# A change to a kernel

A Trainium2 kernel in Tile for eight cores. Each change is traced through the code before it is run; then its result is given, and at the end why.

## The inputs

From the reference program:

~~~python
kernel_name = 'mk_decoder_postln_d1_seqx_r4_d88e9d'
~~~

The reference program's inputs, by name, type and shape, before any split over the cores:

~~~text
x: bfloat16 [4, 512, 256]
ctx_1024: bfloat16 [4, 64, 256]
L0_attn_wq: bfloat16 [256, 256]
L0_attn_wk: bfloat16 [256, 256]
L0_attn_wv: bfloat16 [256, 256]
L0_attn_wo: bfloat16 [256, 256]
L0_xattn_wq: bfloat16 [256, 256]
L0_xattn_bq: bfloat16 [256]
L0_xattn_wk: bfloat16 [256, 256]
L0_xattn_bk: bfloat16 [256]
L0_xattn_wv: bfloat16 [256, 256]
L0_xattn_bv: bfloat16 [256]
L0_xattn_wo: bfloat16 [256, 256]
L0_xattn_bo: bfloat16 [256]
L0_ffn_router_w: bfloat16 [256, 8]
L0_ffn_router_b: bfloat16 [8]
L0_ffn_w1: bfloat16 [8, 256, 256]
L0_ffn_b1: bfloat16 [8, 256]
L0_ffn_w2: bfloat16 [8, 256, 256]
L0_ffn_b2: bfloat16 [8, 256]
~~~

## The kernel

This version passes the check below.

~~~python
import concourse.bass as bass
import concourse.tile as tile
from concourse import mybir
F32 = mybir.dt.float32
BF16 = mybir.dt.bfloat16
ALU = mybir.AluOpType
AF = mybir.ActivationFunctionType
AX = mybir.AxisListType
PSUM = bass.MemoryType.PSUM
NEG = -30000.0
PICKED = -1.0e30
def input_shard_spec():
    return {
        "x": (("core_a", "core_b"), None, None),
        "ctx_1024": (("core_a", "core_b"), None, None),
        "L0_attn_wq": ("hbm", None),
        "L0_attn_wk": ("hbm", None),
        "L0_attn_wv": ("hbm", None),
    }
def kernel(tc, ins, outs):
    nc = tc.nc
    out = outs[0]
    pid = nc.partition_id()
    half = pid % 2
    batch = pid // 2
    with (
        tc.tile_pool(name="const", bufs=1) as cpool,
        tc.tile_pool(name="wts", bufs=1) as wpool,
        tc.tile_pool(name="acts", bufs=1) as apool,
        tc.tile_pool(name="work", bufs=2) as work,
        tc.tile_pool(name="ps", bufs=3, space=PSUM) as ps,
        tc.tile_pool(name="pst", bufs=2, space=PSUM) as pst,
        tc.tile_pool(name="pso", bufs=1, space=PSUM) as pso,
    ):
        ident = cpool.tile([128, 128], BF16, name="ident")
        nc.gpsimd.memset(ident[:], 0.0)
        nc.gpsimd.affine_select(ident[:], ident[:], pattern=[[-1, 128]], compare_op=ALU.not_equal, fill=1.0, base=0, channel_multiplier=1)
        identf = cpool.tile([128, 128], F32, name="identf")
        nc.vector.tensor_copy(identf[:], ident[:])
        causal_r = cpool.tile([128, 128], BF16, name="causal_r")
        nc.gpsimd.memset(causal_r[:], 0.0)
        nc.gpsimd.affine_select(causal_r[:], causal_r[:], pattern=[[-1, 128]], compare_op=ALU.is_ge, fill=NEG, base=0, channel_multiplier=1)
        ones = cpool.tile([128, 512], BF16, name="ones")
        nc.vector.memset(ones[:], 1.0)
        nhalf = cpool.tile([128, 2], F32, name="nhalf")
        nc.vector.memset(nhalf[:], -0.5)
        gm = cpool.tile([128, 8], F32, name="gm")
        nc.gpsimd.memset(gm[:], 1.0)
        nc.gpsimd.affine_select(gm[:], gm[:], pattern=[[-16, 8]], compare_op=ALU.is_ge, fill=0.0, base=0, channel_multiplier=1)
        nc.gpsimd.affine_select(gm[:], gm[:], pattern=[[16, 8]], compare_op=ALU.is_ge, fill=0.0, base=15, channel_multiplier=-1)
        oh8 = cpool.tile([8, 8, 128], BF16, name="oh8")
        nc.gpsimd.memset(oh8[:], 0.0)
        nc.gpsimd.affine_select(oh8[:], oh8[:], pattern=[[-1, 8], [0, 128]], compare_op=ALU.not_equal, fill=1.0, base=0, channel_multiplier=1)
        oh16 = cpool.tile([16, 16, 64], BF16, name="oh16")
        nc.gpsimd.memset(oh16[:], 0.0)
        nc.gpsimd.affine_select(oh16[:], oh16[:], pattern=[[-1, 16], [0, 64]], compare_op=ALU.not_equal, fill=1.0, base=0, channel_multiplier=1)
        isz = cpool.tile([128, 1], F32, name="isz")
        x_bf = apool.tile([128, 4, 256], BF16, name="x_bf")
        nc.sync.dma_start(x_bf[:], ins["x"][0].rearrange("(t p) c -> p t c", p=128))
        w3 = wpool.tile([128, 3, 256], BF16, name="w3")
        for i, n in enumerate(("wq", "wk", "wv")):
            nc.scalar.dma_start(w3[:, i, :], ins["L0_attn_" + n][:, :])
        x_own = apool.tile([128, 2, 256], BF16, name="x_own")
        nc.sync.dma_start(x_own[:], ins["x"][0, bass.ds(half * 256, 256), :].rearrange("(t p) c -> p t c", p=128))
        wo = wpool.tile([128, 2, 256], BF16, name="wo")
        nc.sync.dma_start(wo[:], ins["L0_attn_wo"][:].rearrange("(t p) c -> p t c", p=128))
        xw = {}
        for n in ("wq", "wk", "wv", "wo"):
            xw[n] = wpool.tile([128, 2, 256], BF16, name="x" + n)
            nc.sync.dma_start(xw[n][:], ins["L0_xattn_" + n].rearrange("(t p) c -> p t c", p=128))
        ctx_bf = apool.tile([64, 256], BF16, name="ctx_bf")
        nc.sync.dma_start(ctx_bf[:], ins["ctx_1024"][0])
        bq = wpool.tile([128, 2], BF16, name="bq")
        bk = wpool.tile([128, 2], BF16, name="bk")
        nc.gpsimd.dma_start(bq[:], ins["L0_xattn_bq"][:].rearrange("(t p) -> p t", p=128))
        nc.gpsimd.dma_start(bk[:], ins["L0_xattn_bk"][:].rearrange("(t p) -> p t", p=128))
        bv = wpool.tile([1, 256], BF16, name="bv")
        bo = wpool.tile([1, 256], BF16, name="bo")
        nc.gpsimd.dma_start(bv[:], ins["L0_xattn_bv"][:].unsqueeze(0))
        nc.gpsimd.dma_start(bo[:], ins["L0_xattn_bo"][:].unsqueeze(0))
        rw = wpool.tile([128, 2, 8], BF16, name="rw")
        nc.gpsimd.dma_start(rw[:], ins["L0_ffn_router_w"][:].rearrange("(t p) e -> p t e", p=128))
        rb = wpool.tile([1, 8], BF16, name="rb")
        nc.gpsimd.dma_start(rb[:], ins["L0_ffn_router_b"][:].unsqueeze(0))
        b1 = wpool.tile([128, 8, 2], BF16, name="b1")
        nc.gpsimd.dma_start(b1[:], ins["L0_ffn_b1"][:].rearrange("e (t p) -> p e t", p=128))
        b2 = wpool.tile([8, 256], BF16, name="b2")
        nc.gpsimd.dma_start(b2[:], ins["L0_ffn_b2"][:, :])
        w1 = wpool.tile([128, 8, 2, 256], BF16, name="w1")
        w2 = wpool.tile([128, 8, 2, 256], BF16, name="w2")
        nc.sync.dma_start(w1[:], ins["L0_ffn_w1"][:].rearrange("e (t p) h -> p e t h", p=128))
        nc.sync.dma_start(w2[:], ins["L0_ffn_w2"][:].rearrange("e (t p) h -> p e t h", p=128))
        def transpose_to(dst, srcs, p=128):
            pt = pst.tile([128, len(srcs), 128], BF16, name="pt", tag="pt")
            for i, s in enumerate(srcs):
                nc.tensor.transpose(pt[:, i, :p], s, ident[:p, :p])
            nc.any.tensor_copy(dst, pt[:, :, :p])
        xT = apool.tile([128, 2, 512], BF16, name="xT")
        for c in range(2):
            transpose_to(xT[:, c, :].rearrange("p (t k) -> p t k", t=4), [x_bf[:, t, c * 128:(c + 1) * 128] for t in range(4)])
        w3T = wpool.tile([128, 2, 3, 128], BF16, name="w3T")
        for c in range(2):
            transpose_to(w3T[:, c], [w3[:, i, c * 128:(c + 1) * 128] for i in range(3)])
        def wT(src, name):
            dst = wpool.tile([128, 2, 256], BF16, name=name)
            for c in range(2):
                transpose_to(dst[:, c, :].rearrange("p (t k) -> p t k", t=2), [src[:, t, c * 128:(c + 1) * 128] for t in range(2)])
            return dst
        q_pad = apool.tile([128, 4, 8, 32], BF16, name="q_pad")
        k_pad = apool.tile([128, 4, 8, 32], BF16, name="k_pad")
        v_aug = apool.tile([128, 4, 8, 17], BF16, name="v_aug")
        nc.gpsimd.memset(q_pad[:], 0.0)
        nc.gpsimd.memset(k_pad[:], 0.0)
        nc.gpsimd.memset(v_aug[:], 1.0)
        for t in range(4):
            pq = ps.tile([128, 512], F32, name="pq", tag="ps")
            for c in range(2):
                nc.tensor.matmul(pq[:, :384], xT[:, c, t * 128:(t + 1) * 128], w3T[:, c].rearrange("p a b -> p (a b)"), start=(c == 0), stop=(c == 1))
            y = work.tile([128, 24, 16], BF16, name="y")
            a = work.tile([128, 24, 16], F32, name="a")
            nc.scalar.activation(a[:].rearrange("p a b -> p (a b)"), pq[:, :384], AF.Abs)
            nc.scalar.activation(y[:].rearrange("p a b -> p (a b)"), pq[:, :384], AF.Copy)
            m1 = work.tile([128, 24], F32, name="m1")
            nc.vector.tensor_reduce(m1[:], a[:], AX.X, ALU.max)
            a2 = work.tile([128, 24, 16], F32, name="a2")
            nc.vector.tensor_tensor(a2[:], a[:], m1[:].unsqueeze(2).to_broadcast([128, 24, 16]), ALU.is_lt)
            nc.vector.tensor_tensor(a2[:], a2[:], a[:], ALU.mult)
            m2 = work.tile([128, 24], F32, name="m2")
            nc.vector.tensor_reduce(m2[:], a2[:], AX.X, ALU.max)
            keep = work.tile([128, 24, 16], BF16, name="keep")
            nc.vector.tensor_tensor(keep[:], a[:], m2[:].unsqueeze(2).to_broadcast([128, 24, 16]), ALU.is_ge)
            nc.vector.tensor_tensor(q_pad[:, t, :, 0:16], y[:, 0:8], keep[:, 0:8], ALU.mult)
            nc.vector.tensor_tensor(k_pad[:, t, :, 0:16], y[:, 8:16], keep[:, 8:16], ALU.mult)
            nc.vector.tensor_tensor(v_aug[:, t, :, 0:16], y[:, 16:24], keep[:, 16:24], ALU.mult)
        qT = apool.tile([128, 2, 512], BF16, name="qT")
        kT = apool.tile([128, 2, 512], BF16, name="kT")
        for g in range(2):
            for (src, dst, sc) in ((q_pad, qT, 0.25), (k_pad, kT, 1.0)):
                pt = pst.tile([128, 4, 128], BF16, name="pt", tag="pt")
                for t in range(4):
                    nc.tensor.transpose(pt[:, t, :], src[:, t, 4 * g:4 * g + 4, :].rearrange("p a b -> p (a b)"), ident[:])
                nc.scalar.activation(dst[:, g, :].rearrange("p (t k) -> p t k", t=4), pt[:], AF.Copy, scale=sc)
        o_own = apool.tile([128, 4, 128], BF16, name="o_own")
        for t in range(4):
            W = 128 * (t + 1)
            po = pso.tile([128, 8, 16], F32, name="po", tag="po")
            den = work.tile([128, 8], F32, name="den")
            for h in range(8):
                g, j = h // 4, h % 4
                sl = slice(32 * j, 32 * j + 16)
                psc = ps.tile([128, 512], F32, name="psc", tag="ps")
                nc.tensor.matmul(psc[:, :W], qT[sl, g, t * 128:(t + 1) * 128], kT[sl, g, :W], start=True, stop=False)
                nc.tensor.matmul(psc[:, t * 128:W], ident[:], causal_r[:], start=False, stop=True)
                buf = work.tile([128, 512], F32, name="buf")
                nc.scalar.activation(buf[:, :W], psc[:, :W], AF.Copy)
                top = work.tile([128, 8, 8], F32, name="top")
                for r in range(8):
                    nc.vector.max(top[:, r, :], buf[:, :W])
                    nc.vector.match_replace(buf[:, :W], top[:, r, :], buf[:, :W], PICKED)
                nm = work.tile([128, 1], F32, name="nm")
                nc.vector.tensor_scalar(nm[:], top[:, 0, 0:1], -1.0, None, ALU.mult)
                p = work.tile([128, 512], BF16, name="p")
                nc.scalar.activation(p[:, :W], psc[:, :W], AF.Exp, bias=nm[:])
                pm = work.tile([128, 512], BF16, name="pm")
                nc.vector.scalar_tensor_tensor(pm[:, :W], buf[:, :W], PICKED * 0.5, p[:, :W], ALU.is_lt, ALU.mult, accum_out=den[:, h:h + 1])
                pt = pst.tile([128, 4, 128], BF16, name="pt", tag="pt")
                for c in range(t + 1):
                    nc.tensor.transpose(pt[:, c, :], pm[:, c * 128:(c + 1) * 128], ident[:])
                pmT = work.tile([128, 4, 128], BF16, name="pmT")
                nc.scalar.activation(pmT[:, :t + 1], pt[:, :t + 1], AF.Copy)
                for c in range(t + 1):
                    nc.tensor.matmul(po[:, h, :], pmT[:, c, :], v_aug[:, c, h, 0:16], start=(c == 0), stop=(c == t))
            rden = work.tile([128, 8], F32, name="rden")
            nc.vector.reciprocal(rden[:], den[:])
            nc.vector.tensor_tensor(o_own[:, t, :].rearrange("p (h d) -> p h d", h=8), po[:], rden[:].unsqueeze(2).to_broadcast([128, 8, 16]), ALU.mult)
        oT_own = apool.tile([128, 512], BF16, name="oT_own")
        transpose_to(oT_own[:].rearrange("p (t k) -> p t k", t=4), [o_own[:, t, :] for t in range(4)])
        oT_all = apool.tile([128, 8, 512], BF16, name="oT_all")
        with tc.collective(replica_groups=[list(range(8))], shared_outs=[oT_all[:]], sems=1) as cc:
            inc = cc.remote_dma_broadcast_einops(oT_all[:], oT_own[:], remote_sem=cc.sems[0], repeat="R p f -> S p R f")
            cc.wait_inc(cc.sems[0], inc, acquire=[oT_all[:]])
        oT = apool.tile([128, 2, 256], BF16, name="oT")
        nc.vector.tensor_copy(
            oT[:].unsqueeze(1).unsqueeze(3),
            oT_all[:].rearrange("p (b s) (h t) -> p b s h t", b=4, h=2)[:, bass.ds(batch, 1), :, bass.ds(half, 1), :],
        )
        def layernorm(y, dst, dst_bf=None):
            st = work.tile([128, 6], F32, name="st")
            mv = work.tile([128, 2], F32, name="mv")
            nc.vector.bn_stats(st[:], y)
            nc.vector.bn_aggr(mv[:], st[:])
            rs = work.tile([128, 1], F32, name="rs")
            nc.gpsimd.tensor_scalar(rs[:], mv[:, 1:2], 1e-5, 1.0, ALU.add, ALU.mult)
            nc.gpsimd.tensor_tensor(rs[:], rs[:], nhalf[:, 0:1], ALU.pow)
            nc.vector.tensor_scalar(dst, y, mv[:, 0:1], rs[:], ALU.subtract, ALU.mult)
        woT = wT(wo, "woT")
        x1 = apool.tile([128, 2, 256], F32, name="x1")
        x1b = apool.tile([128, 2, 256], BF16, name="x1b")
        for t in range(2):
            pa = ps.tile([128, 512], F32, name="pa", tag="ps")
            for c in range(2):
                nc.tensor.matmul(pa[:, :256], oT[:, c, t * 128:(t + 1) * 128], woT[:, c, :], start=(c == 0), stop=(c == 1))
            y1 = work.tile([128, 256], F32, name="y1")
            nc.vector.tensor_tensor(y1[:], pa[:, :256], x_own[:, t, :], ALU.add)
            layernorm(y1[:], x1[:, t, :])
            nc.scalar.activation(x1b[:, t, :], x1[:, t, :], AF.Copy)
        x1T = apool.tile([128, 2, 256], BF16, name="x1T")
        for c in range(2):
            transpose_to(x1T[:, c, :].rearrange("p (t k) -> p t k", t=2), [x1b[:, t, c * 128:(c + 1) * 128] for t in range(2)])
        xwT = {n: wT(xw[n], "xT" + n) for n in ("wq", "wk", "wv", "wo")}
        ctxT = apool.tile([128, 2, 64], BF16, name="ctxT")
        transpose_to(ctxT[:], [ctx_bf[:, c * 128:(c + 1) * 128] for c in range(2)], p=64)
        bqf = wpool.tile([128, 2], F32, name="bqf")
        bkf = wpool.tile([128, 2], F32, name="bkf")
        nc.vector.tensor_copy(bqf[:], bq[:])
        nc.vector.tensor_scalar(bkf[:], bk[:], 0.25, None, ALU.mult)
        kbd = apool.tile([128, 2, 8, 64], BF16, name="kbd")
        for d in range(2):
            pk = ps.tile([128, 512], F32, name="pk", tag="ps")
            for c in range(2):
                nc.tensor.matmul(pk[:, :64], xwT["wk"][:, c, d * 128:(d + 1) * 128], ctxT[:, c, :], start=(c == 0), stop=(c == 1))
            k2 = work.tile([128, 64], F32, name="k2")
            nc.scalar.activation(k2[:], pk[:, :64], AF.Identity, bias=bkf[:, d:d + 1], scale=0.25)
            for h in range(8):
                nc.vector.tensor_scalar(kbd[:, d, h, :], k2[:], gm[:, h:h + 1], None, ALU.mult)
        vbd = apool.tile([128, 8, 2, 17], BF16, name="vbd")
        nc.gpsimd.memset(vbd[:], 0.0)
        nc.gpsimd.memset(vbd[0:64, :, 0, 16:17], 1.0)
        nc.gpsimd.memset(vbd[64:128, :, 1, 16:17], 1.0)
        pv = ps.tile([128, 512], F32, name="pv", tag="ps")
        for i in range(2):
            sl = slice(64 * i, 64 * i + 64)
            for c in range(2):
                nc.tensor.matmul(pv[sl, :256], ctxT[:, c, :], xwT["wv"][:, c, :], start=(c == 0), stop=False)
            nc.tensor.matmul(pv[sl, :256], ones[0:1, 0:64], bv[:], start=False, stop=True)
        for i in range(2):
            sl = slice(64 * i, 64 * i + 64)
            nc.vector.tensor_copy(vbd[sl, :, i, 0:16], pv[sl, :256].rearrange("p (a b d) -> p a b d", b=2, d=16)[:, :, i, :])
        q2T = apool.tile([128, 2, 256], BF16, name="q2T")
        for d in range(2):
            pq = ps.tile([128, 512], F32, name="pq", tag="ps")
            for c in range(2):
                nc.tensor.matmul(pq[:, :256], xwT["wq"][:, c, d * 128:(d + 1) * 128], x1T[:, c, :], start=(c == 0), stop=(c == 1))
            nc.scalar.activation(q2T[:, d, :], pq[:, :256], AF.Identity, bias=bqf[:, d:d + 1])
        m2T = apool.tile([16, 256], BF16, name="m2T")
        for t in range(2):
            mx = work.tile([128, 16], F32, name="mx")
            for d in range(2):
                psr = ps.tile([128, 512], F32, name="psr", tag="ps")
                nc.tensor.matmul(psr[:], q2T[:, d, t * 128:(t + 1) * 128], kbd[:, d].rearrange("p a b -> p (a b)"), start=True, stop=True)
                nc.vector.tensor_reduce(mx[:, 8 * d:8 * d + 8], psr[:].rearrange("p (a b) -> p a b", a=8), AX.X, ALU.max)
            mb = work.tile([128, 16], BF16, name="mb")
            nc.vector.tensor_scalar(mb[:], mx[:], -1.0, None, ALU.mult)
            pt = pst.tile([128, 4, 128], BF16, name="pt", tag="pt")
            nc.tensor.transpose(pt[:16, 0, :], mb[:], ident[:])
            nc.vector.tensor_copy(m2T[:, t * 128:(t + 1) * 128], pt[:16, 0, :])
        p2 = apool.tile([128, 8, 256], BF16, name="p2")
        for pr in range(8):
            d = pr // 4
            psc = ps.tile([128, 512], F32, name="psc", tag="ps")
            nc.tensor.matmul(psc[:, :256], kbd[:, d, 2 * (pr % 4):2 * (pr % 4) + 2, :].rearrange("p a b -> p (a b)"), q2T[:, d, :], start=True, stop=False)
            nc.tensor.matmul(psc[:, :256], oh16[:, 2 * pr:2 * pr + 2, :].rearrange("p a b -> p (a b)"), m2T[:], start=False, stop=True)
            nc.scalar.activation(p2[:, pr, :], psc[:, :256], AF.Exp)
        o2 = apool.tile([128, 2, 256], BF16, name="o2")
        for t in range(2):
            po2 = ps.tile([128, 16, 17], F32, name="po2", tag="ps")
            for pr in range(8):
                nc.tensor.matmul(po2[:, 2 * pr:2 * pr + 2, :].rearrange("p a b -> p (a b)"), p2[:, pr, t * 128:(t + 1) * 128], vbd[:, pr].rearrange("p a b -> p (a b)"), start=True, stop=True)
            rd = work.tile([128, 16], F32, name="rd")
            nc.vector.reciprocal(rd[:], po2[:, :, 16])
            nc.vector.tensor_tensor(o2[:, t, :].rearrange("p (h d) -> p h d", h=16), po2[:, :, 0:16], rd[:].unsqueeze(2).to_broadcast([128, 16, 16]), ALU.mult)
        o2T = apool.tile([128, 2, 256], BF16, name="o2T")
        for c in range(2):
            transpose_to(o2T[:, c, :].rearrange("p (t k) -> p t k", t=2), [o2[:, t, c * 128:(c + 1) * 128] for t in range(2)])
        x2 = apool.tile([128, 2, 256], F32, name="x2")
        for t in range(2):
            pa = ps.tile([128, 512], F32, name="pa", tag="ps")
            for c in range(2):
                nc.tensor.matmul(pa[:, :256], o2T[:, c, t * 128:(t + 1) * 128], xwT["wo"][:, c, :], start=(c == 0), stop=False)
            nc.tensor.matmul(pa[:, :256], ones[0:1, 0:128], bo[:], start=False, stop=True)
            y1 = work.tile([128, 256], F32, name="y1")
            nc.vector.tensor_tensor(y1[:], pa[:, :256], x1[:, t, :], ALU.add)
            layernorm(y1[:], x2[:, t, :])
        x2Tf = apool.tile([128, 2, 256], F32, name="x2Tf")
        x2T = apool.tile([128, 2, 256], BF16, name="x2T")
        for c in range(2):
            ptf = ps.tile([128, 512], F32, name="ptf", tag="ps")
            for t in range(2):
                nc.tensor.transpose(ptf[:, t * 128:(t + 1) * 128], x2[:, t, c * 128:(c + 1) * 128], identf[:])
            nc.vector.tensor_copy(x2Tf[:, c, :], ptf[:, :256])
            nc.scalar.activation(x2T[:, c, :], ptf[:, :256], AF.Copy)
        rwf = wpool.tile([128, 2, 8], F32, name="rwf")
        nc.vector.tensor_copy(rwf[:], rw[:])
        rbf = wpool.tile([1, 8], F32, name="rbf")
        nc.vector.tensor_copy(rbf[:], rb[:])
        onef = cpool.tile([128, 128], F32, name="onef")
        nc.vector.memset(onef[:], 1.0)
        wm = apool.tile([128, 2, 8], F32, name="wm")
        psum_s = pso.tile([8, 2], F32, name="psum_s", tag="sums")
        oh = {}
        for t in range(2):
            pl = ps.tile([128, 512], F32, name="pl", tag="ps")
            for c in range(2):
                nc.tensor.matmul(pl[:, :8], x2Tf[:, c, t * 128:(t + 1) * 128], rwf[:, c, :], start=(c == 0), stop=False)
            nc.tensor.matmul(pl[:, :8], onef[0:1, :], rbf[:], start=False, stop=True)
            lg = work.tile([128, 8], F32, name="lg")
            nc.vector.tensor_copy(lg[:], pl[:, :8])
            t8 = work.tile([128, 8], F32, name="t8")
            nc.vector.max(t8[:], lg[:])
            e2 = work.tile([128, 1], F32, name="e2")
            df = work.tile([128, 1], F32, name="df")
            nc.vector.tensor_tensor(df[:], t8[:, 1:2], t8[:, 0:1], ALU.subtract)
            nc.scalar.activation(e2[:], df[:], AF.Exp)
            g1 = work.tile([128, 1], F32, name="g1")
            nc.vector.tensor_scalar(g1[:], e2[:], 1.0, None, ALU.add)
            nc.vector.reciprocal(g1[:], g1[:])
            g2 = work.tile([128, 1], F32, name="g2")
            nc.vector.tensor_tensor(g2[:], g1[:], e2[:], ALU.mult)
            oh[t, 0] = apool.tile([128, 8], F32, name=f"oh{t}0")
            oh[t, 1] = apool.tile([128, 8], F32, name=f"oh{t}1")
            nc.vector.tensor_scalar(oh[t, 0][:], lg[:], t8[:, 0:1], g1[:], ALU.is_equal, ALU.mult)
            nc.vector.tensor_scalar(oh[t, 1][:], lg[:], t8[:, 1:2], g2[:], ALU.is_equal, ALU.mult)
            nc.vector.tensor_tensor(wm[:, t, :], oh[t, 0][:], oh[t, 1][:], ALU.add)
        for i in range(2):
            for t in range(2):
                nc.tensor.matmul(psum_s[:, i:i + 1], oh[t, i][:], onef[:, 0:1], start=(t == 0), stop=(t == 1))
        sums = apool.tile([8, 2], F32, name="sums")
        nc.vector.tensor_copy(sums[:], psum_s[:])
        all_sums = apool.tile([8, 8, 2], F32, name="all_sums")
        with tc.collective(replica_groups=[list(range(8))], shared_outs=[all_sums[:]], sems=1) as cc:
            inc = cc.remote_dma_broadcast_einops(all_sums[:], sums[:], remote_sem=cc.sems[0], repeat="R p f -> S p R f")
            cc.wait_inc(cc.sems[0], inc, acquire=[all_sums[:]])
        tot = apool.tile([8, 2], F32, name="tot")
        nc.vector.tensor_reduce(tot[:], all_sums[:].rearrange("p r i -> p i r"), AX.X, ALU.add)
        rank_row = nc.inline_tensor(__import__("numpy").array([[1.0] * 8] + [[0.0] * 8] * 7, dtype="float32"), name="is_rank0")
        flag = apool.tile([8, 1], F32, name="flag")
        nc.sync.dma_start(flag[:], rank_row[bass.ds(pid, 1), :].rearrange("a p -> p a"))
        nc.vector.tensor_scalar(tot[:], tot[:], flag[:], None, ALU.mult)
        nc.vector.tensor_tensor(wm[0:8, 0, 0:2], wm[0:8, 0, 0:2], tot[:], ALU.add)
        wmb = apool.tile([128, 2, 8], BF16, name="wmb")
        nc.vector.tensor_scalar(wmb[:], wm[:], 320.0, None, ALU.min)
        wmT = apool.tile([8, 256], BF16, name="wmT")
        pt = pst.tile([128, 4, 128], BF16, name="pt", tag="pt")
        for t in range(2):
            nc.tensor.transpose(pt[:8, t, :], wmb[:, t, :], ident[:])
        nc.vector.tensor_copy(wmT[:].rearrange("p (t k) -> p t k", t=2), pt[:8, 0:2, :])
        b1f = wpool.tile([128, 8, 2], F32, name="b1f")
        nc.vector.tensor_copy(b1f[:], b1[:])
        hm = apool.tile([128, 8, 2, 256], BF16, name="hm")
        for e in range(8):
            pb = ps.tile([128, 512], F32, name="pb", tag="ps")
            nc.tensor.matmul(pb[:, :256], oh8[:, e, :], wmT[:], start=True, stop=True)
            wb = work.tile([128, 256], BF16, name="wb")
            nc.scalar.activation(wb[:], pb[:, :256], AF.Copy)
            xin = work.tile([128, 2, 256], BF16, name="xin")
            nc.vector.tensor_tensor(xin[:], x2T[:], wb[:].unsqueeze(1).to_broadcast([128, 2, 256]), ALU.mult)
            ph = ps.tile([128, 2, 256], F32, name="ph", tag="ps")
            for hc in range(2):
                for c in range(2):
                    nc.tensor.matmul(ph[:, hc, :], w1[:, e, c, hc * 128:(hc + 1) * 128], xin[:, c, :], start=(c == 0), stop=(c == 1))
            hh = work.tile([128, 2, 256], BF16, name="hh")
            for hc in range(2):
                nc.scalar.activation(hh[:, hc, :], ph[:, hc, :], AF.Gelu, bias=b1f[:, e, hc:hc + 1])
            nc.vector.tensor_tensor(hm[:, e], hh[:], wb[:].unsqueeze(1).to_broadcast([128, 2, 256]), ALU.mult)
        fin = apool.tile([128, 2, 256], BF16, name="fin")
        for t in range(2):
            pf = ps.tile([128, 512], F32, name="pf", tag="ps")
            tk = slice(t * 128, (t + 1) * 128)
            for e in range(8):
                for hc in range(2):
                    nc.tensor.matmul(pf[:, :256], hm[:, e, hc, tk], w2[:, e, hc, :], start=(e == 0 and hc == 0), stop=False)
            nc.tensor.matmul(pf[:, :256], wmT[:, tk], b2[:], start=False, stop=True)
            y1 = work.tile([128, 256], F32, name="y1")
            nc.vector.tensor_tensor(y1[:], pf[:, :256], x2[:, t, :], ALU.add)
            layernorm(y1[:], fin[:, t, :])
        every = apool.tile([128, 8, 512], BF16, name="every")
        with tc.collective(replica_groups=[list(range(8))], shared_outs=[every[:]], sems=1) as cc:
            inc = cc.remote_dma_broadcast_einops(every[:], fin[:].rearrange("p t c -> p (t c)"), remote_sem=cc.sems[0], repeat="R p f -> S p R f")
            cc.wait_inc(cc.sems[0], inc, acquire=[every[:]])
        ov = out[:].rearrange("b (s t p) c -> p (b s) t c", p=128, t=2)
        ev = every[:].rearrange("p r (t c) -> p r t c", t=2)
        for i in range(4):
            eng = (nc.sync, nc.scalar)[i % 2]
            eng.dma_start(ov[:, 2 * i:2 * i + 2], ev[:, 2 * i:2 * i + 2])
~~~

## The check

Each version is built for the chip and then run in the instruction-level simulator with its race detector on. The run must end, and the outputs must be finite and agree with the reference within bounds. A version can fail by a data race, a semaphore race, a deadlock, NaN or inf, wrong values, a read of memory that it has not written, or a refusal by the build. The simulator fills memory that was never written with NaN and refuses most reads of bytes that still belong to an earlier tile. Tile gives a tile its slot at its first write; tiles of one tag take their slots in the order in which the code first writes them, while other ready work may be reordered; a deadlock over slots is found when the kernel is built.

## Change 1, to the kernel above

~~~diff
--- before.py
+++ after.py
@@ -1,3 +1,5 @@
+import ml_dtypes
+import numpy as np
 import concourse.bass as bass
 import concourse.tile as tile
 from concourse import mybir
@@ -17,6 +19,42 @@
         "L0_attn_wk": ("hbm", None),
         "L0_attn_wv": ("hbm", None),
     }
+C_ID, C_CT, C_M1, C_M2, C_TRI, C_IOTA, C_RA, C_MB, C_MC, C_SB, C_SC, C_TROW = (
+    0, 128, 256, 384, 512, 640, 768, 774, 779, 797, 809, 817)
+C_N = 817 + 512
+def _constants():
+    k = np.arange(128)[:, None]
+    q = np.arange(128)[None, :]
+    cb = np.zeros((128, C_N), np.float32)
+    cb[:, C_ID:C_ID + 128] = k == q
+    cb[:, C_CT:C_CT + 128] = np.where(k > q, NEG, 0.0)
+    lt = (k < q).astype(np.float32)
+    cb[:, C_M1:C_M1 + 128] = np.where(k == q, -1024.0, 1.0 - lt)
+    cb[:, C_M2:C_M2 + 128] = np.where(k == q, -1024.0, lt)
+    cb[:, C_TRI:C_TRI + 128] = lt
+    cb[:, C_IOTA:C_IOTA + 128] = q + 1
+    cb[:, C_RA:C_RA + 6] = [1, -1, 0, 1, 1, 0]
+    for j in range(4):
+        r = 32 * j + 16
+        cb[r, C_MB] = 4
+        cb[r + 1, C_MB] = 512
+        cb[r + 2, C_MB + 1 + j] = 4
+        for g in range(2):
+            cb[r, C_MC + 9 * g] = 4
+            cb[r + 1, C_MC + 9 * g] = 512
+            cb[r + 2, C_MC + 9 * g + 1 + 4 * g + j] = 4
+    cb[:12, C_SB:C_SB + 12] = lt[:12, :12]
+    cb[:8, C_SC:C_SC + 8] = lt[:8, :8]
+    cb[0, C_TROW:C_TROW + 512] = np.repeat(np.arange(4) * 128, 128)
+    cf = np.zeros((128, 512 + 128 + 16), np.float32)
+    cf[:, :512] = np.arange(512)
+    cf[:, 512:640] = np.eye(128)
+    cf[:, 640:656] = np.repeat(np.arange(4) * 128, 4)
+    qp = np.zeros((128, 4, 8, 32), np.float32)
+    qp[:, :, :, 16] = np.arange(128)[:, None, None]
+    qp[:, :, :, 17] = np.arange(4)[None, :, None]
+    qp[:, :, :, 18] = 1
+    return cb.astype(ml_dtypes.bfloat16), cf, qp.astype(ml_dtypes.bfloat16).reshape(128, 1024)
 def kernel(tc, ins, outs):
     nc = tc.nc
     out = outs[0]
@@ -28,18 +66,20 @@
         tc.tile_pool(name="wts", bufs=1) as wpool,
         tc.tile_pool(name="acts", bufs=1) as apool,
         tc.tile_pool(name="work", bufs=2) as work,
-        tc.tile_pool(name="ps", bufs=3, space=PSUM) as ps,
-        tc.tile_pool(name="pst", bufs=2, space=PSUM) as pst,
+        tc.tile_pool(name="ab", bufs=2, space=PSUM) as psab,
+        tc.tile_pool(name="ps", bufs=2, space=PSUM) as ps,
+        tc.tile_pool(name="pst", bufs=1, space=PSUM) as pst,
         tc.tile_pool(name="pso", bufs=1, space=PSUM) as pso,
     ):
-        ident = cpool.tile([128, 128], BF16, name="ident")
-        nc.gpsimd.memset(ident[:], 0.0)
-        nc.gpsimd.affine_select(ident[:], ident[:], pattern=[[-1, 128]], compare_op=ALU.not_equal, fill=1.0, base=0, channel_multiplier=1)
-        identf = cpool.tile([128, 128], F32, name="identf")
-        nc.vector.tensor_copy(identf[:], ident[:])
-        causal_r = cpool.tile([128, 128], BF16, name="causal_r")
-        nc.gpsimd.memset(causal_r[:], 0.0)
-        nc.gpsimd.affine_select(causal_r[:], causal_r[:], pattern=[[-1, 128]], compare_op=ALU.is_ge, fill=NEG, base=0, channel_multiplier=1)
+        cbn, cfn, qpn = _constants()
+        cb = cpool.tile([128, C_N], BF16, name="cb")
+        cf = cpool.tile([128, 656], F32, name="cf")
+        q_pad = apool.tile([128, 4, 8, 32], BF16, name="q_pad")
+        nc.scalar.dma_start(cb[:], nc.inline_tensor(cbn, name="const_bf")[:, :])
+        nc.gpsimd.dma_start(q_pad[:].rearrange("p t h d -> p (t h d)"), nc.inline_tensor(qpn, name="const_qp")[:, :])
+        nc.gpsimd.dma_start(cf[:], nc.inline_tensor(cfn, name="const_f")[:, :])
+        ident = cb[:, C_ID:C_ID + 128]
+        identf = cf[:, 512:640]
         ones = cpool.tile([128, 512], BF16, name="ones")
         nc.vector.memset(ones[:], 1.0)
         nhalf = cpool.tile([128, 2], F32, name="nhalf")
@@ -106,12 +146,12 @@
             for c in range(2):
                 transpose_to(dst[:, c, :].rearrange("p (t k) -> p t k", t=2), [src[:, t, c * 128:(c + 1) * 128] for t in range(2)])
             return dst
-        q_pad = apool.tile([128, 4, 8, 32], BF16, name="q_pad")
         k_pad = apool.tile([128, 4, 8, 32], BF16, name="k_pad")
         v_aug = apool.tile([128, 4, 8, 17], BF16, name="v_aug")
-        nc.gpsimd.memset(q_pad[:], 0.0)
         nc.gpsimd.memset(k_pad[:], 0.0)
         nc.gpsimd.memset(v_aug[:], 1.0)
+        qs = apool.tile([128, 4, 8], F32, name="qs")
+        m1s = []
         for t in range(4):
             pq = ps.tile([128, 512], F32, name="pq", tag="ps")
             for c in range(2):
@@ -120,13 +160,15 @@
             a = work.tile([128, 24, 16], F32, name="a")
             nc.scalar.activation(a[:].rearrange("p a b -> p (a b)"), pq[:, :384], AF.Abs)
             nc.scalar.activation(y[:].rearrange("p a b -> p (a b)"), pq[:, :384], AF.Copy)
-            m1 = work.tile([128, 24], F32, name="m1")
+            m1 = apool.tile([128, 24], F32, name=f"m1_{t}")
             nc.vector.tensor_reduce(m1[:], a[:], AX.X, ALU.max)
             a2 = work.tile([128, 24, 16], F32, name="a2")
             nc.vector.tensor_tensor(a2[:], a[:], m1[:].unsqueeze(2).to_broadcast([128, 24, 16]), ALU.is_lt)
             nc.vector.tensor_tensor(a2[:], a2[:], a[:], ALU.mult)
             m2 = work.tile([128, 24], F32, name="m2")
+            m1s.append(m1)
             nc.vector.tensor_reduce(m2[:], a2[:], AX.X, ALU.max)
+            nc.vector.tensor_tensor(qs[:, t, :], m1[:, 0:8], m2[:, 0:8], ALU.add)
             keep = work.tile([128, 24, 16], BF16, name="keep")
             nc.vector.tensor_tensor(keep[:], a[:], m2[:].unsqueeze(2).to_broadcast([128, 24, 16]), ALU.is_ge)
             nc.vector.tensor_tensor(q_pad[:, t, :, 0:16], y[:, 0:8], keep[:, 0:8], ALU.mult)
@@ -138,41 +180,233 @@
             for (src, dst, sc) in ((q_pad, qT, 0.25), (k_pad, kT, 1.0)):
                 pt = pst.tile([128, 4, 128], BF16, name="pt", tag="pt")
                 for t in range(4):
-                    nc.tensor.transpose(pt[:, t, :], src[:, t, 4 * g:4 * g + 4, :].rearrange("p a b -> p (a b)"), ident[:])
+                    nc.tensor.transpose(pt[:, t, :], src[:, t, 4 * g:4 * g + 4, :].rearrange("p a b -> p (a b)"), ident)
                 nc.scalar.activation(dst[:, g, :].rearrange("p (t k) -> p t k", t=4), pt[:], AF.Copy, scale=sc)
+        km = apool.tile([128, 8], F32, name="km")
+        nc.vector.tensor_tensor(km[:], m1s[0][:, 8:16], m1s[1][:, 8:16], ALU.max)
+        for t in (2, 3):
+            nc.vector.tensor_tensor(km[:], km[:], m1s[t][:, 8:16], ALU.max)
+        pk8 = ps.tile([128, 512], F32, name="pk8", tag="ps")
+        nc.tensor.transpose(pk8[:8, :128], km[:], identf)
+        kmx = apool.tile([8, 1], F32, name="kmx")
+        nc.vector.tensor_reduce(kmx[:], pk8[:8, :128], AX.X, ALU.max)
+        kdiag = apool.tile([8, 8], F32, name="kdiag")
+        nc.vector.tensor_scalar(kdiag[:], identf[:8, :8], kmx[:], None, ALU.mult)
+        onef = cpool.tile([128, 128], F32, name="onef")
+        nc.vector.memset(onef[:], 1.0)
+        pkb = ps.tile([128, 512], F32, name="pkb", tag="ps")
+        nc.tensor.matmul(pkb[:, :8], onef[0:8, :], kdiag[:], start=True, stop=True)
+        bound = apool.tile([128, 4, 8], F32, name="bound")
+        nc.vector.tensor_tensor(bound[:], qs[:], pkb[:, :8].unsqueeze(1).to_broadcast([128, 4, 8]), ALU.mult)
+        ones128 = ones[:, 0:128]
+        sA = [apool.tile([128, 1024], BF16, name=f"sA{i}") for i in range(4)]
+        sE = [apool.tile([128, 512], BF16, name=f"sE{i}") for i in range(4)]
+        for i in range(4):
+            nc.gpsimd.memset(sA[i][:, 0:64], -1.0)
+            nc.gpsimd.memset(sE[i][:, 0:64], -1.0)
+            nc.gpsimd.memset(sA[i][0:64, 0:64], 1.0)
+            nc.gpsimd.memset(sE[i][0:64, 0:64], 1.0)
+        eps = cpool.tile([128, 2], F32, name="eps")
+        nc.gpsimd.memset(eps[:, 0:1], -1e-30)
+        nc.gpsimd.memset(eps[:, 1:2], 1e-30)
+        causal_t = cb[:, C_CT:C_CT + 128]
         o_own = apool.tile([128, 4, 128], BF16, name="o_own")
-        for t in range(4):
-            W = 128 * (t + 1)
-            po = pso.tile([128, 8, 16], F32, name="po", tag="po")
-            den = work.tile([128, 8], F32, name="den")
-            for h in range(8):
+        misc = pso.tile([128, 512], F32, name="misc")
+        cnt = [misc[:, 32 * g:32 * g + 32].rearrange("p (t h x) -> p t h x", t=4, h=4) for g in range(2)]
+        pos = [misc[:, 64 + 68 * i:132 + 68 * i].rearrange("p (t d) -> p t d", t=4) for i in range(4)]
+        hard = apool.tile([128, 2, 4, 4], BF16, name="hard")
+        state = {}
+        def stage1(pr):
+            pc = ps.tile([128, 2, 256], F32, name="pc", tag="ps")
+            eC = work.tile([128, 2, 256], BF16, name="eC")
+            sC = work.tile([128, 2, 256], BF16, name="sC")
+            eA = []
+            for i in range(2):
+                h = 2 * pr + i
                 g, j = h // 4, h % 4
                 sl = slice(32 * j, 32 * j + 16)
-                psc = ps.tile([128, 512], F32, name="psc", tag="ps")
-                nc.tensor.matmul(psc[:, :W], qT[sl, g, t * 128:(t + 1) * 128], kT[sl, g, :W], start=True, stop=False)
-                nc.tensor.matmul(psc[:, t * 128:W], ident[:], causal_r[:], start=False, stop=True)
-                buf = work.tile([128, 512], F32, name="buf")
-                nc.scalar.activation(buf[:, :W], psc[:, :W], AF.Copy)
-                top = work.tile([128, 8, 8], F32, name="top")
-                for r in range(8):
-                    nc.vector.max(top[:, r, :], buf[:, :W])
-                    nc.vector.match_replace(buf[:, :W], top[:, r, :], buf[:, :W], PICKED)
-                nm = work.tile([128, 1], F32, name="nm")
-                nc.vector.tensor_scalar(nm[:], top[:, 0, 0:1], -1.0, None, ALU.mult)
-                p = work.tile([128, 512], BF16, name="p")
-                nc.scalar.activation(p[:, :W], psc[:, :W], AF.Exp, bias=nm[:])
-                pm = work.tile([128, 512], BF16, name="pm")
-                nc.vector.scalar_tensor_tensor(pm[:, :W], buf[:, :W], PICKED * 0.5, p[:, :W], ALU.is_lt, ALU.mult, accum_out=den[:, h:h + 1])
-                pt = pst.tile([128, 4, 128], BF16, name="pt", tag="pt")
-                for c in range(t + 1):
-                    nc.tensor.transpose(pt[:, c, :], pm[:, c * 128:(c + 1) * 128], ident[:])
-                pmT = work.tile([128, 4, 128], BF16, name="pmT")
-                nc.scalar.activation(pmT[:, :t + 1], pt[:, :t + 1], AF.Copy)
-                for c in range(t + 1):
-                    nc.tensor.matmul(po[:, h, :], pmT[:, c, :], v_aug[:, c, h, 0:16], start=(c == 0), stop=(c == t))
-            rden = work.tile([128, 8], F32, name="rden")
-            nc.vector.reciprocal(rden[:], den[:])
-            nc.vector.tensor_tensor(o_own[:, t, :].rearrange("p (h d) -> p h d", h=8), po[:], rden[:].unsqueeze(2).to_broadcast([128, 8, 16]), ALU.mult)
+                pa = psab.tile([128, 1024], F32, name="pa", tag="ab")
+                for c, dst in ((0, pa[:, 0:512]), (1, pa[:, 512:896]), (3, pa[:, 896:1024]), (2, pc[:, i, :])):
+                    nc.tensor.matmul(dst, kT[sl, g, c * 128:(c + 1) * 128], qT[sl, g, c * 128:512], start=True, stop=False)
+                    nc.tensor.matmul(dst[:, 0:128], ident, causal_t, start=False, stop=True)
+                e = work.tile([128, 1024], BF16, name="eA", bufs=4)
+                b = 2 * (pr % 2) + i
+                nc.scalar.activation(sA[b][:, 64:1024], pa[:, 64:1024], AF.Sign, bias=eps[:, 0:1])
+                nc.scalar.activation(sE[b][:, 64:512], pa[:, 64:512], AF.Sign, bias=eps[:, 1:2])
+                nc.scalar.activation(e[:], pa[:], AF.Exp)
+                eA.append(e)
+            nc.scalar.activation(sC[:], pc[:], AF.Sign, bias=eps[:, 0:1])
+            nc.scalar.activation(eC[:], pc[:], AF.Exp)
+            state[pr] = (eA, eC, sC)
+        def chunk(a, c_, i, b, c, t):
+            if c == 0:
+                return a[:, 128 * t:128 * t + 128]
+            if c == 1:
+                return a[:, 512 + 128 * (t - 1):512 + 128 * t]
+            if c == 3:
+                return a[:, 896:1024]
+            return c_[:, i, 128 * (t - 2):128 * (t - 1)]
+        def count(pr):
+            eA, eC, sC = state[pr]
+            for i in range(2):
+                h = 2 * pr + i
+                g, j = h // 4, h % 4
+                b = 2 * (pr % 2) + i
+                for t in range(4):
+                    dst = cnt[g][:, t, j, :]
+                    nc.tensor.matmul(dst, sA[b][:, 128 * t:128 * t + 128], cb[:, C_RA:C_RA + 2], start=True, stop=False)
+                    nc.tensor.matmul(dst, sE[b][:, 128 * t:128 * t + 128], cb[:, C_RA + 2:C_RA + 4], start=False, stop=(t == 0))
+                    for c in range(1, t + 1):
+                        nc.tensor.matmul(dst, chunk(sA[b], sC, i, b, c, t), cb[:, C_RA + 4:C_RA + 6], start=False, stop=(c == t))
+        def finish(pr):
+            eA, eC, sC = state.pop(pr)
+            pC = work.tile([128, 2, 256], BF16, name="pC")
+            nc.vector.scalar_tensor_tensor(pC[:].rearrange("p a b -> p (a b)"), sC[:].rearrange("p a b -> p (a b)"), 0.0, eC[:].rearrange("p a b -> p (a b)"), ALU.max, ALU.mult)
+            for i in range(2):
+                h = 2 * pr + i
+                b = 2 * (pr % 2) + i
+                pA = work.tile([128, 1024], BF16, name="pA")
+                nc.vector.scalar_tensor_tensor(pA[:, 512:1024], sA[b][:, 512:1024], 0.0, eA[i][:, 512:1024], ALU.max, ALU.mult)
+                rk = ps.tile([128, 512], F32, name="rk", tag="ps")
+                nc.tensor.matmul(rk[:], cb[:, C_M1:C_M1 + 128], sA[b][:, 0:512], start=True, stop=False)
+                nc.tensor.matmul(rk[:], cb[:, C_M2:C_M2 + 128], sE[b][:], start=False, stop=False)
+                nc.tensor.matmul(rk[:, 128:512], ones128, sA[b][:, 512:896], start=False, stop=False)
+                nc.tensor.matmul(rk[:, 384:512], ones128, sA[b][:, 896:1024], start=False, stop=False)
+                nc.tensor.matmul(rk[:, 256:512], ones128, sC[:, i, :], start=False, stop=False)
+                nc.tensor.matmul(rk[:], ones[0:1, 0:128], cb[0:1, C_TROW:C_TROW + 512], start=False, stop=True)
+                nc.vector.scalar_tensor_tensor(pA[:, 0:512], rk[:], 0.0, eA[i][:, 0:512], ALU.is_le, ALU.mult)
+                po = pos[h % 4]
+                for t in range(4):
+                    for c in range(t + 1):
+                        nc.tensor.matmul(po[:, t, :], chunk(pA, pC, i, b, c, t), v_aug[:, c, h, :], start=(c == 0), stop=(c == t))
+                rd = work.tile([128, 4], F32, name="rd")
+                nc.vector.reciprocal(rd[:], po[:, :, 16])
+                nc.vector.tensor_tensor(o_own[:, :, 16 * h:16 * h + 16], po[:, :, 0:16], rd[:].unsqueeze(2).to_broadcast([128, 4, 16]), ALU.mult)
+        def flags(g):
+            ct = work.tile([128, 4, 4], F32, name="ct")
+            fl = work.tile([128, 4, 4], F32, name="fl")
+            f2 = work.tile([128, 4, 4], F32, name="f2")
+            bd = cf[:, 640:656].rearrange("p (t h) -> p t h", t=4)
+            nc.vector.tensor_tensor(ct[:], cnt[g][:, :, :, 0], bd, ALU.add)
+            nc.vector.tensor_tensor(fl[:], cnt[g][:, :, :, 1], ct[:], ALU.add)
+            nc.vector.tensor_scalar(fl[:], fl[:], 0.0, None, ALU.is_lt)
+            nc.vector.scalar_tensor_tensor(fl[:], ct[:], 0.0, fl[:], ALU.is_gt, ALU.max)
+            nc.vector.tensor_scalar(f2[:], bound[:, :, 4 * g:4 * g + 4], 280.0, None, ALU.is_gt)
+            nc.vector.tensor_tensor(hard[:, g], fl[:], f2[:], ALU.max)
+        def search(name, H, n, heads, kcols, tri_c, groups):
+            nk = kcols // 128
+            pp = ps.tile([128, 512], F32, name="pp", tag="ps")
+            nc.tensor.matmul(pp[:n, 0:1], H, ones[:, 0:1], start=True, stop=True)
+            tot = work.tile([n, 128], BF16, name="tot" + name)
+            nc.vector.tensor_copy(tot[:], pp[:n, 0:1].to_broadcast([n, 128]))
+            pp2 = ps.tile([128, 512], F32, name="pp2", tag="ps")
+            nc.tensor.matmul(pp2[:, :n], cb[:, C_TRI:C_TRI + 128], H, start=True, stop=False)
+            nc.tensor.matmul(pp2[:, :n], tot[:], cb[:n, tri_c:tri_c + n], start=False, stop=True)
+            slot = work.tile([128, n], BF16, name="slot" + name)
+            nc.vector.scalar_tensor_tensor(slot[:], pp2[:, :n], 1.0, H, ALU.add, ALU.mult)
+            G = work.tile([128, n, 128], BF16, name="G" + name, bufs=1)
+            nc.vector.tensor_tensor(G[:], cb[:, C_IOTA:C_IOTA + 128].unsqueeze(1).to_broadcast([128, n, 128]), slot[:].unsqueeze(2).to_broadcast([128, n, 128]), ALU.is_equal)
+            yield
+            ng = len(groups)
+            ph = ps.tile([128, 2, 128], F32, name="phq", tag="ps")
+            for gi, g in enumerate(groups):
+                for j in range(4):
+                    cols = [(i, t) for i, (t, h) in enumerate(heads) if h == 4 * g + j]
+                    for a, (i, t) in enumerate(cols):
+                        nc.tensor.matmul(ph[32 * j:32 * j + 32, gi, :], q_pad[:, t, 4 * g + j, :], G[:, i, :], start=(a == 0), stop=(a == len(cols) - 1))
+            qh = work.tile([128, 2, 128], BF16, name="qh" + name)
+            nc.scalar.activation(qh[:, :ng], ph[:, :ng], AF.Copy, scale=0.25)
+            nh = 4 * ng
+            mc = C_MB if ng == 1 else C_MC
+            pm_ = ps.tile([128, 512], F32, name="pmeta", tag="ps")
+            for gi in range(ng):
+                nc.tensor.matmul(pm_[:, :1 + nh], qh[:, gi, :], cb[:, mc + 9 * gi:mc + 9 * gi + 1 + nh], start=(gi == 0), stop=(gi == ng - 1))
+            meta = work.tile([128, 9], F32, name="meta" + name)
+            nc.vector.tensor_copy(meta[:, :1 + nh], pm_[:, :1 + nh])
+            qb = work.tile([128, 1], F32, name="qb" + name)
+            nc.vector.tensor_scalar(qb[:], meta[:, 0:1], 1e6, 5e5, ALU.mult, ALU.add)
+            ramp = work.tile([128, 512], F32, name="ramp" + name, bufs=1)
+            nc.scalar.activation(ramp[:, :kcols], cf[:, :kcols], AF.Identity, bias=qb[:], scale=-1e6)
+            psh = ps.tile([128, 512], F32, name="psh", tag="ps")
+            for gi, g in enumerate(groups):
+                nc.tensor.matmul(psh[:, :kcols], qh[:, gi, :], kT[:, g, :kcols], start=(gi == 0), stop=(gi == ng - 1))
+            s = work.tile([128, 512], F32, name="s" + name, bufs=1)
+            nc.vector.tensor_tensor(s[:, :kcols], psh[:, :kcols], ramp[:, :kcols], ALU.min)
+            yield
+            buf = work.tile([128, 512], F32, name="buf" + name, bufs=1)
+            top = work.tile([128, 8, 8], F32, name="top" + name)
+            for r in range(8):
+                src = s if r == 0 else buf
+                nc.vector.max(top[:, r, :], src[:, :kcols])
+                nc.vector.match_replace(buf[:, :kcols], top[:, r, :], src[:, :kcols], PICKED)
+                if r == 0:
+                    nm = work.tile([128, 1], F32, name="nm" + name)
+                    nc.vector.tensor_scalar(nm[:], top[:, 0, 0:1], -1.0, None, ALU.mult)
+                    p = work.tile([128, 512], BF16, name="p" + name, bufs=1)
+                    nc.scalar.activation(p[:, :kcols], s[:, :kcols], AF.Exp, bias=nm[:])
+                if r % 2 == 1:
+                    yield
+            den = work.tile([128, 1], F32, name="den" + name)
+            pm = work.tile([128, 512], BF16, name="pm" + name, bufs=1)
+            nc.vector.scalar_tensor_tensor(pm[:, :kcols], buf[:, :kcols], PICKED * 0.5, p[:, :kcols], ALU.is_lt, ALU.mult, accum_out=den[:])
+            pt = pst.tile([128, 4, 128], BF16, name="pt", tag="pt")
+            for c in range(nk):
+                nc.tensor.transpose(pt[:, c, :], pm[:, c * 128:(c + 1) * 128], ident)
+            pmT = work.tile([128, 4, 128], BF16, name="pmT" + name, bufs=1)
+            nc.scalar.activation(pmT[:, :nk], pt[:, :nk], AF.Copy)
+            hs = work.tile([128, 8], F32, name="hs" + name)
+            nc.vector.reciprocal(den[:], den[:])
+            nc.vector.tensor_scalar(hs[:, :nh], meta[:, 1:1 + nh], den[:], None, ALU.mult)
+            pv = ps.tile([128, 8, 16], F32, name="pvh", tag="ps")
+            h0 = 4 * groups[0]
+            for c in range(nk):
+                nc.tensor.matmul(pv[:, :nh, :], pmT[:, c, :], v_aug[:, c, h0:h0 + nh, 0:16], start=(c == 0), stop=(c == nk - 1))
+            oh_ = work.tile([128, 8, 16], BF16, name="oh" + name)
+            nc.vector.tensor_tensor(oh_[:, :nh, :], pv[:, :nh, :], hs[:, :nh].unsqueeze(2).to_broadcast([128, nh, 16]), ALU.mult)
+            sc = work.tile([128, 512], BF16, name="sc" + name, bufs=1)
+            nc.vector.tensor_scalar(sc[:, :kcols], cf[:, :kcols], meta[:, 0:1], None, ALU.is_equal)
+            pad = ps.tile([128, 4, 8, 16], F32, name="pad", tag="ps")
+            for t in sorted({t for t, _ in heads}):
+                nc.tensor.matmul(pad[:, t, :nh, :], sc[:, 128 * t:128 * t + 128], oh_[:, :nh, :], start=True, stop=True)
+            hm_ = hard[:].bitcast(mybir.dt.uint16)
+            for g in groups:
+                for t in sorted({t for t, _ in heads}):
+                    gi = 4 * (g - groups[0])
+                    nc.vector.copy_predicated(
+                        o_own[:, t, 64 * g:64 * g + 64].rearrange("p (h d) -> p h d", h=4),
+                        hm_[:, g, t, :].unsqueeze(2).to_broadcast([128, 4, 16]),
+                        pad[:, t, gi:gi + 4, :])
+            yield
+        def step(*its):
+            for it in its:
+                next(it, None)
+        hB = [[(t, 4 * g + j) for t in (1, 2, 3) for j in range(4)] for g in range(2)]
+        hC = [(0, h) for h in range(8)]
+        stage1(0)
+        stage1(1)
+        count(0)
+        finish(0)
+        count(1)
+        finish(1)
+        flags(0)
+        sB0 = search("B0", hard[:, 0, 1:4, :].rearrange("p t h -> p (t h)"), 12, hB[0], 512, C_SB, (0,))
+        stage1(2)
+        step(sB0)
+        count(2)
+        step(sB0)
+        finish(2)
+        stage1(3)
+        step(sB0, sB0)
+        count(3)
+        flags(1)
+        sB1 = search("B1", hard[:, 1, 1:4, :].rearrange("p t h -> p (t h)"), 12, hB[1], 512, C_SB, (1,))
+        hardC = apool.tile([128, 8], BF16, name="hardC")
+        nc.vector.tensor_copy(hardC[:].rearrange("p (g h) -> p g h", g=2), hard[:, :, 0, :])
+        sC_ = search("Cx", hardC[:], 8, hC, 128, C_SC, (0, 1))
+        step(sB1, sC_, sB0, sB1, sC_)
+        finish(3)
+        for _ in range(8):
+            step(sB0, sB1, sC_)
         oT_own = apool.tile([128, 512], BF16, name="oT_own")
         transpose_to(oT_own[:].rearrange("p (t k) -> p t k", t=4), [o_own[:, t, :] for t in range(4)])
         oT_all = apool.tile([128, 8, 512], BF16, name="oT_all")
@@ -252,7 +486,7 @@
             mb = work.tile([128, 16], BF16, name="mb")
             nc.vector.tensor_scalar(mb[:], mx[:], -1.0, None, ALU.mult)
             pt = pst.tile([128, 4, 128], BF16, name="pt", tag="pt")
-            nc.tensor.transpose(pt[:16, 0, :], mb[:], ident[:])
+            nc.tensor.transpose(pt[:16, 0, :], mb[:], ident)
             nc.vector.tensor_copy(m2T[:, t * 128:(t + 1) * 128], pt[:16, 0, :])
         p2 = apool.tile([128, 8, 256], BF16, name="p2")
         for pr in range(8):
@@ -286,17 +520,15 @@
         for c in range(2):
             ptf = ps.tile([128, 512], F32, name="ptf", tag="ps")
             for t in range(2):
-                nc.tensor.transpose(ptf[:, t * 128:(t + 1) * 128], x2[:, t, c * 128:(c + 1) * 128], identf[:])
+                nc.tensor.transpose(ptf[:, t * 128:(t + 1) * 128], x2[:, t, c * 128:(c + 1) * 128], identf)
             nc.vector.tensor_copy(x2Tf[:, c, :], ptf[:, :256])
             nc.scalar.activation(x2T[:, c, :], ptf[:, :256], AF.Copy)
         rwf = wpool.tile([128, 2, 8], F32, name="rwf")
         nc.vector.tensor_copy(rwf[:], rw[:])
         rbf = wpool.tile([1, 8], F32, name="rbf")
         nc.vector.tensor_copy(rbf[:], rb[:])
-        onef = cpool.tile([128, 128], F32, name="onef")
-        nc.vector.memset(onef[:], 1.0)
         wm = apool.tile([128, 2, 8], F32, name="wm")
-        psum_s = pso.tile([8, 2], F32, name="psum_s", tag="sums")
+        psum_s = misc[0:8, 0:2]
         oh = {}
         for t in range(2):
             pl = ps.tile([128, 512], F32, name="pl", tag="ps")
@@ -325,7 +557,7 @@
             for t in range(2):
                 nc.tensor.matmul(psum_s[:, i:i + 1], oh[t, i][:], onef[:, 0:1], start=(t == 0), stop=(t == 1))
         sums = apool.tile([8, 2], F32, name="sums")
-        nc.vector.tensor_copy(sums[:], psum_s[:])
+        nc.vector.tensor_copy(sums[:], psum_s)
         all_sums = apool.tile([8, 8, 2], F32, name="all_sums")
         with tc.collective(replica_groups=[list(range(8))], shared_outs=[all_sums[:]], sems=1) as cc:
             inc = cc.remote_dma_broadcast_einops(all_sums[:], sums[:], remote_sem=cc.sems[0], repeat="R p f -> S p R f")
@@ -342,7 +574,7 @@
         wmT = apool.tile([8, 256], BF16, name="wmT")
         pt = pst.tile([128, 4, 128], BF16, name="pt", tag="pt")
         for t in range(2):
-            nc.tensor.transpose(pt[:8, t, :], wmb[:, t, :], ident[:])
+            nc.tensor.transpose(pt[:8, t, :], wmb[:, t, :], ident)
         nc.vector.tensor_copy(wmT[:].rearrange("p (t k) -> p t k", t=2), pt[:8, 0:2, :])
         b1f = wpool.tile([128, 8, 2], F32, name="b1f")
         nc.vector.tensor_copy(b1f[:], b1[:])
~~~

### Trace

1. The diff in order.
- New host function `_constants()`: `cb` (128 x 1329 bf16), `cf` (128 x 656 fp32), `qp` (128 x 1024 bf16).
- PSUM pools: new `ab` (2 bufs), `ps` 3 to 2, `pst` 2 to 1, `pso` 1.
- `ident`, `identf` and the mask become slices of DMA-loaded tiles, and `q_pad` is loaded rather than cleared.
- `m1` goes to `apool` as four tiles, and `qs` is added.
- `km`, `kmx`, `bound`, `sA`, `sE`, `eps`, `misc` and `hard` are new.
- The per-tile top-64 loop becomes `stage1`, `count`, `finish`, `flags` and the generator `search`.
- `onef` moves earlier, and `psum_s` becomes `misc[0:8, 0:2]`.

2. PSUM space. `pa` is [128, 1024] fp32, 4 KiB, two banks; two slots take 4. `ps` takes 2, `pst` 1 (`pt` is 1 KiB), `misc` 1. The total is 8 of 8, and tags `po` and `sums` are gone. It fits exactly. Inside `misc`, `cnt` covers 0..63 and `pos[3]` ends at 64 + 272 = 336, below 512.

3. Constant columns. `C_RA` 768+6=774; `C_MB` 5 wide to 779; `C_MC` 2*9 to 797; `C_SB` 12 to 809; `C_SC` 8 to 817; `C_TROW` 512 to 1329. There is no overlap. Values 1..128, -1024, 512 and 384 are exact in bf16.

4. `stage1`, pr 0. Each chunk writes scores as [key, query]: c=0 in columns 0..511, c=1 512..895, c=3 896..1023, c=2 in `pc[:, i]`. `causal_t` holds NEG where k > q, correct for the transposed layout and placed on each diagonal block. Does the c=3 `start=True` in bank 1 spoil c=1? The Trainium skill's PSUM page says a first matmul clears bits, not data, over its bank, and c=1 has already stopped. `pc` i=0 has likewise stopped before i=1 starts. No column of `pa` is left unwritten before `AF.Exp` reads all 1024.

5. Could the two heads' different row tiles collide in `pc`? Head i=0 uses partitions 32j, i=1 uses 32(j+1). Between their writes to `pc` stand full-height `ident` matmuls, which use every row group, so the two row tiles are not adjacent in the queue. Same-bank reads by ACT are waits Tile makes.

6. Open groups in `misc`. `count` issues one group per (t, j): `start=True` on `sA`, `stop` on the last, before the next group. `finish` does the same for `po[:, t, :]`. A reordered start would destroy an open sum, but all are one tile and one bank, where Tile keeps TensorE instructions in queue order. Finished data survives later clears.

7. Meaning of the signs. `sA` is +1 for a score above 1e-30, `sE` +1 for a score of at least zero. For P positives, `cnt[...,0]` is 2P - 128(t+1); adding `bd` = 128t gives 2P - 128, hard when P > 64. `cnt[...,1]` is 2*Z0, so the other flag is P + Z0 < 64. For queries 0..63, 64 rows are preset +1 and 64 rows -1, giving P = 64, not hard, as all their keys belong to the top 64.

8. `rk` for a zero-scored key k: later keys add `sA`, earlier ones `sE`, other chunks `sA`, plus 128t. That is 2(P + Zbefore) - 127, at most zero exactly when P + Zbefore is at most 63. A positive key gets -2048 and a negative one +2048, and the rest is at most about 511. This matches picking zeros in index order, as `match_replace` appears to, and the columns 128:512, 256:512 and 384:512 match the chunk widths.

9. Exp without a maximum: is overflow possible? `bound` is (m1+m2)*kmax unscaled, and above 280 (scaled score 70) the query is hard. exp(70) is finite. An easy query at 64 or later includes a score of at least 0, so its denominator is at least 1. A hard query might give a bad intermediate, for example with P + Z0 = 0, but with two of sixteen entries kept, most scores are zero, so this is remote.

10. `search` B0: `pp2` gives an exclusive prefix over partitions plus totals of earlier columns; `slot` is prefix+1 on hard entries. `G` is one-hot for slots 1..128. `heads` order (t, j) equals the "(t h)" flattening, and `hardC` is (g h), matching `hC`.

11. `qh` gathers the query in its head's quadrant; rows 16, 17, 18 carry p/4, t/4, 1/4. `meta` gives p + 128t and the head one-hot. Do these rows disturb `psh`? `k_pad` columns 16..31 stay zero from its memset, so they add 0. All four quadrants of `ph` are written. An unused slot has pos 0, head weights 0 and den 1, so it adds zero.

12. Capacity: more than 128 hard queries in a search would get `pad` = 0 through `copy_predicated`. With an overlap chance near 0.24, about 12% of keys are positive: 61 at query 511. Hard rows in B lie mainly at the end of t=3, perhaps 50 to 100 per four heads; Cx has about 8 to 12 per head over eight heads. That probably fits 128, but the input values are not printed. This remains the one value risk.

13. Slots and liveness. No `ps` tile lives across a `yield`: `pp`, `pp2`, `ph`, `pm_` and `psh` are read in their own segment. `pv` and `pad` at most need two. `eA` has 4 bufs for pairs 0 and 1; `stage1(2)` follows `finish(1)`, and `stage1(3)` follows `finish(2)`. Search tiles carry per-search names. Could names alone fail to separate slots? The four `xwT` tiles live together in a one-buffer pool under the one variable `dst`, so names separate them. No cycle appears.

14. Order of `o_own`. `search` has seven segments. `sB0` has taken five before `count(3)` and takes the sixth before `finish(3)`; `sB1` and `sC_` take two each. All `copy_predicated` writes therefore follow every `finish`. Its mask is `hard` viewed as uint16, 0x3F80 or 0, and its data is one fp32 PSUM input at partition 0. The Trainium skill does not say whether fp32 data into a bf16 output is accepted here; that is a small build risk.

15. Remaining operands. Every two-input Vector instruction has at most one PSUM tensor, as the PSUM page requires. GpSimd touches only SBUF. `ident` and `identf` are APs everywhere they are passed without `[:]`. `psum_s` reuses `cnt` columns only after both `flags` read them, and Tile orders this within `misc`. `onef` exists before its uses.

16. Weighing. The riskiest access is the shared `misc` bank, closed by sequential groups with `stop` before the next `start` in one tile. Remaining doubts are the 128-slot capacity and the mixed-dtype `copy_predicated`; neither is shown to fail. The forecast is a pass.

Verdict before the run: it passes the check (chance of passing: 77 in 100).

### Result

The version failed with a data race.

~~~text
concourse.bass_interp.WorkerRaceCondition: Worker process crashed during simulation: 1 (exit code 1), 2 (exit code 1), 3 (exit code 1), 4 (exit code 1), 5 (exit code 1), 6 (exit code 1), 7 (exit code 1), 8 (exit code 1)
Worker 1 raised bass_rust.PsumBankConflict: PSUM bank conflict (core 0): PE WRITE(pc_371) and the earlier PE WRITE(pc_371) both use PSUM bank 4, partitions 0-31, and nothing orders them: the earlier instruction is PE instruction #84 and engine PE is only synchronized with PE instructions through #70. PSUM collision: two Tensor Engine matmuls from different row tiles (stationary operands at SBUF partitions 0 and 32, tiling mode 32x128) write the same PSUM bank quadrant (partitions 0-127 and 0-127) without ordering. The PE array runs different row tiles of one tiling mode concurrently; on trn2 t [cut]
Prior Instruction I-381 :  PE Matmult out=[dt.float32@pc_371_set:[[512, 128], [1, 256]]] in=[dt.bfloat16@qT_299_set+256:[[1024, 16], [1, 256]], dt.bfloat16@kT_300_set+256:[[1024, 16], [1, 128]]] start_tensor_calc=True stop_tensor_calc=False tile_size=(32, 128) tile_position=(0, 0) ldweights=False  layer=timed_kernel
Current Instruction I-394 :  PE Matmult out=[dt.float32@pc_371_set+256:[[512, 128], [1, 256]]] in=[dt.bfloat16@qT_299_set+33024:[[1024, 16], [1, 256]], dt.bfloat16@kT_300_set+33024:[[1024, 16], [1, 128]]] start_tensor_calc=True stop_tensor_calc=False tile_size=(32, 128) tile_position=(32, 0) ldweights=False  layer=timed_kernel
Prior Instruction Traceback:
File "kernel.py", line 385, in kernel
stage1(0)
File "kernel.py", line 230, in stage1
nc.tensor.matmul(dst, kT[sl, g, c * 128:(c + 1) * 128], qT[sl, g, c * 128:512], start=True, stop=False)
~~~

## Trying a fix

The message names two TensorE writes to `pc_371` in bank 4, both `start_tensor_calc=True`: prior I-381 at `tile_position=(0, 0)`, current I-394 at `(32, 0)`, offset 256. They are `stage1(0)`'s c=2 matmuls for i=0 and i=1, whose operands start at partition 32*j, j=0 and 1. The new line `pc = ps.tile([128, 2, 256], ...)` puts both heads' halves, 2 KiB together, in one bank. Step 5 saw the pair but took the full-height `ident` matmuls between them for order; the detector does not: PE is synchronized only through #70, the current write is #84. The message is cut after "on trn2 t". A repair can wait or separate banks. One `pc` per head, read by ACT before its slot returns, gives both. `pa` is already per head; `misc` sees only 128-row operands.

~~~diff
--- before.py
+++ after.py
@@ -218,5 +218,4 @@
         state = {}
         def stage1(pr):
-            pc = ps.tile([128, 2, 256], F32, name="pc", tag="ps")
             eC = work.tile([128, 2, 256], BF16, name="eC")
             sC = work.tile([128, 2, 256], BF16, name="sC")
@@ -227,5 +226,6 @@
                 sl = slice(32 * j, 32 * j + 16)
                 pa = psab.tile([128, 1024], F32, name="pa", tag="ab")
-                for c, dst in ((0, pa[:, 0:512]), (1, pa[:, 512:896]), (3, pa[:, 896:1024]), (2, pc[:, i, :])):
+                pc = ps.tile([128, 256], F32, name="pc", tag="ps")
+                for c, dst in ((0, pa[:, 0:512]), (1, pa[:, 512:896]), (3, pa[:, 896:1024]), (2, pc[:])):
                     nc.tensor.matmul(dst, kT[sl, g, c * 128:(c + 1) * 128], qT[sl, g, c * 128:512], start=True, stop=False)
                     nc.tensor.matmul(dst[:, 0:128], ident, causal_t, start=False, stop=True)
@@ -236,6 +236,6 @@
                 nc.scalar.activation(e[:], pa[:], AF.Exp)
                 eA.append(e)
-            nc.scalar.activation(sC[:], pc[:], AF.Sign, bias=eps[:, 0:1])
-            nc.scalar.activation(eC[:], pc[:], AF.Exp)
+                nc.scalar.activation(sC[:, i, :], pc[:], AF.Sign, bias=eps[:, 0:1])
+                nc.scalar.activation(eC[:, i, :], pc[:], AF.Exp)
             state[pr] = (eA, eC, sC)
         def chunk(a, c_, i, b, c, t):
~~~

Each head's c=2 scores now sit in a tile of their own. Two live tiles never share a bank, and a slot taken again waits for the ACT reads of its last tile, which themselves waited for its matmuls. The pools still total 8 banks, and each `pc` is released inside its head's pass, so no slot cycle appears. Values are unchanged. The open risks are the 128-slot capacity of `search` and a fault after this early stop. Chance of passing: 80 in 100.

The patched version passed the check.

The pass confirms that separate banks remove the reported conflict; the patched version was not run on a chip. The patch cures the fault: each slot's reuse waits for ACT's reads. It gives up one joint `AF.Sign` and one joint `AF.Exp` per pair for two each. "the current write is #84" is false: #84 is the earlier instruction, I-381. Only the three hunks together were tested.

## Why change 1 failed

The Trainium skill's PSUM page decides it: different row tiles may not access one bank at once, and software must order them; Tile gives two TensorE writes to one bank queue order only. Before the change each head had its own `psc`, whose slot waited for its readers.

The page measured such collisions on a chip. Here seven matmuls lie between the two writes, four of them full-height, and whether those keep the two apart on a chip was not tested.

The trace in hindsight. Step 5 found the very pair and closed it wrongly: "so the two row tiles are not adjacent in the queue". Queue distance is not a wait. Its other ground, "Same-bank reads by ACT are waits Tile makes", does not help, since both `activation` reads of `pc` come after the second head's write. The printed `sl = slice(32 * j, 32 * j + 16)` beside one shared `pc`, with the PSUM page's warning about row tiles, showed the fault before the run.

Step 6's queue order suffices for its own full-height groups, but not across row tiles. Step 16 therefore named the wrong bank as the riskiest: the fault lay in `pc`, not in `misc`.

Step 8's "at most about 511" leaves out the 128t term. For t = 3 the rest can reach 511 + 384 = 895, which is still below 2048, so its conclusion stands.

Step 14 miscounts: `sB0` has taken four segments before `count(3)` and five before `finish(3)`. Its conclusion stands, as `copy_predicated` is in the seventh. The doubts of steps 12 and 14, slot capacity and the predicated copy's dtypes, concern code that the patched version keeps and that passed the check.

To carry over. When matmuls of one tiling mode whose operands start in different 32-partition groups come to write the same 32-partition quadrant of one PSUM bank, check for a real wait or an explicit drain between the two row tiles; queue position and disjoint columns do not supply one.
